# A change to a kernel

A Trainium2 kernel in raw Bass. Each change is traced through the code before it is run; then its result is given, and at the end why.

## The inputs

From the reference program:

~~~python
kernel_name = 'mk_gnn_resnorm_d4_gnn_r32_c1c59d'
~~~

The reference program's inputs, by name, type and shape:

~~~text
x: float32 [3125, 64]
src: int32 [53125]
dst: int32 [53125]
edge_weight: float32 [53125]
edge_weight1: float32 [53125, 1]
node_vec1: float32 [3125, 1]
L0_gnn_W1: float32 [64, 64]
L0_gnn_b1: float32 [64]
L0_gnn_W2: float32 [64, 64]
L0_gnn_b2: float32 [64]
L1_gnn_eW1: float32 [129, 128]
L1_gnn_eb1: float32 [128]
L1_gnn_eW2: float32 [128, 128]
L1_gnn_eb2: float32 [128]
L1_gnn_nW1: float32 [192, 128]
L1_gnn_nb1: float32 [128]
L1_gnn_nW2: float32 [128, 64]
L1_gnn_nb2: float32 [64]
L2_gnn_W1: float32 [64, 1]
L2_gnn_W2: float32 [64, 1]
L2_gnn_W3: float32 [64, 64]
L2_gnn_W4: float32 [64, 192]
L3_gnn_W: float32 [11, 64, 64]
L3_gnn_bias: float32 [64]
~~~

## The kernel

This version passes the check below. Parts that the changes do not touch are left out, as marked.

~~~python
import math
import numpy as np
import concourse.bass as bass
from concourse import mybir
from contextlib import ExitStack, contextmanager
F32, BF16, I32 = mybir.dt.float32, mybir.dt.bfloat16, mybir.dt.int32
ALU = mybir.AluOpType
ACT = mybir.ActivationFunctionType
X = mybir.AxisListType.X
P = 128
V, E, D, H = 3125, 53125, 64, 128
NB = 25
B = V // NB
CH = E // B
W = 18
# ... lines 16 to 20 left out
KMAX = 10
REC = 8
DUP = 4
WP = 7
STEP = 96
DIAG = 108
ST = 20
# ... lines 28 to 35 left out
        self.eng, self.sem, self.base, self.n = eng, sem, 0, 0
# ... lines 37 to 40 left out
    def wait(self):
        self.eng.wait_ge(self.sem, self.base + self.n)
def in_pairs(eng, count, body, last=0):
# ... lines 44 to 52 left out
def place_edges(nc, a, c, t):
    with ExitStack() as s:
        sb = lambda n, sh, d: s.enter_context(nc.sbuf_tensor(n, sh, d))
        sem = lambda n: s.enter_context(nc.semaphore(n))
# ... lines 57 to 167 left out
        d1, keyed, totals, chained, ranked, hit_ready, hit_used, slotted, placed_in, counted2, cast, cut = map(sem, (
            "place_step", "keyed", "totals", "chained", "ranked", "hit_ready", "hit_used", "slotted", "placed_in",
            "placed_sum", "weights_cast", "weights_cut"))
        SET = 5
        wins = ((0, 13), (13, NB))
        with nc.Block() as block:
            @block.vector
            def _(dve):
# ... lines 176 to 193 left out
                for g in range(0, NB, SET):
                    some, half = slice(g * W, (g + SET) * W), slice(g * W // 2, (g + SET) * W // 2)
# ... lines 196 to 268 left out
            def _(pe):
# ... lines 270 to 277 left out
                for b in range(NB):
# ... lines 279 to 281 left out
                    mine = oh[:, b * W:(b + 1) * W, :]
# ... lines 283 to 329 left out
        HOT = 11
# ... lines 331 to 338 left out
        with nc.Block() as block:
# ... lines 340 to 381 left out
            def _(act):
# ... lines 383 to 387 left out
                def body(b, k):
                    act.wait_ge(stage_set, b + 1)
                    act.wait_ge(act_ready, b)
                    for j in range(HOT, W):
                        last = nc.scalar.activation(away[:, j - HOT, :], c.iota1_bf[:], ACT.Abs,
                                                    bias=stage[:, k, j - HOT:j - HOT + 1], scale=-1.0)
# ... lines 394 to 401 left out
def edge_tables(nc, c, t, slots):
    with ExitStack() as s:
        sb = lambda n, sh, d: s.enter_context(nc.sbuf_tensor(n, sh, d))
        sem = lambda n: s.enter_context(nc.semaphore(n))
# ... lines 406 to 415 left out
        with nc.Block() as block:
# ... lines 417 to 440 left out
            def _(pe):
                for bank, (lo, hi) in enumerate(held):
                    for i in range(lo, hi):
                        f, j = divmod(i, 5)
                        if f == 0:
                            pe.wait_ge(packed, 2)
                            some = t.dense[:, 5 * j:5 * j + 5, :].rearrange("p c t -> p (c t)")
                        elif i < NB:
                            pe.wait_ge(tabbed, f)
                            some = tab[:, f - 1, 5 * j:5 * j + 5, :].rearrange("p c b -> p (c b)")
                        else:
                            pe.wait_ge(overs, 1)
                            some = over[:]
# ... lines 454 to 466 left out
def l0_inputs(nc, ctx, t):
    sb = lambda n, sh, d: ctx.enter_context(nc.sbuf_tensor(f"L0_{n}", sh, d))
    sem = lambda n: ctx.enter_context(nc.semaphore(f"L0_{n}"))
    l = Bag()
    l.W1, l.W2, l.b1, l.b2 = sb("W1", [B, D], F32), sb("W2", [P, D], F32), sb("b1", [D, 1], F32), sb("b2", [B, D], F32)
    l.groups = [range(g, min(g + 6, NB)) for g in range(0, NB, 6)]
    xa = t.xa[:].rearrange("p b d -> p (b d)")
# ... lines 474 to 477 left out
def load_xT(sp, a, l, g):
    lo, hi = l.groups[g][0] * B, (l.groups[g][-1] + 1) * B
    sp.dma_start(l.xT[g % 2][0:D, 0:hi - lo], a["xT"][:, lo:hi]).then_inc(l.xT_in[g % 2], 16)
def l1_weights(nc, ctx):
    sb = lambda n, sh, d: ctx.enter_context(nc.sbuf_tensor(f"L1_{n}", sh, d))
# ... lines 483 to 487 left out
    w.w_in = ctx.enter_context(nc.semaphore("L1_weights_in"))
# ... lines 489 to 499 left out
def count_matrices(nc, a, c, t, m2_d, rows_d, l0):
    with ExitStack() as s:
        sb = lambda n, sh, d: s.enter_context(nc.sbuf_tensor(n, sh, d))
        sem = lambda n: s.enter_context(nc.semaphore(n))
        pb = lambda n: s.enter_context(nc.psum_tensor(n, [P, 512], F32))
        NG, NU, EV, MV = len(GROUPS), 3, 7, 6
# ... lines 506 to 519 left out
        src1 = t.src1[:].rearrange("p (c b) -> p c b", b=NB)
        dst1 = t.dst1[:].rearrange("p (c b) -> p c b", b=NB)
        wparts = t.wparts[:].rearrange("p k (c b) -> p k c b", b=NB)
        with nc.Block() as block:
# ... lines 524 to 534 left out
            def _(dve):
# ... lines 536 to 550 left out
                def one_hots(k, g):
                    n, u = 2 * len(GROUPS[g]), min(g // 2, NU - 1)
                    lo = 8 * g - 16 * u
# ... lines 554 to 637 left out
            def _(sp):
# ... lines 639 to 644 left out
                def send_rows(u, m):
                    some, cut = slice(u * NB + m, (u + 1) * NB, 4), STEP * m % P
# ... lines 647 to 670 left out
        last = nc.tensor.matmul(ps[:, 0:3 * D], mat[0:B, kb, ob * B:ob * B + P],
                                parts[:, kb].rearrange("p r d -> p (r d)"), start=(kb == 0), stop=(kb == NB - 1))
    return last
def split(nc, S, parts, src, rest):
    S(nc.vector.tensor_copy(parts(0), src))
    S.wait()
    S(nc.vector.tensor_tensor(rest, src, parts(0), ALU.subtract))
    S.wait()
    S(nc.vector.tensor_copy(parts(1), rest))
    S.wait()
    return nc.vector.tensor_tensor(parts(2), rest, parts(1), ALU.subtract)
# ... lines 682 to 684 left out
def normalize(nc, dve, S, y, stats, mv, std, rstd, out, var_ready, std_ready, counted=0, known=0, chunks=1,
              chunk_done=None):
    S.wait()
    for b in range(counted, NB):
        S(nc.vector.bn_stats(stats[:, b, :], y[:, b, :]))
    S.wait()
    for b in range(known, NB):
        last = nc.vector.bn_aggr(mv[:, b, :], stats[:, b, :])
    last.then_inc(var_ready, 1)
    dve.wait_ge(var_ready, 1)
    S(nc.vector.tensor_tensor(y[:], y[:], mv[:, :, 0:1].broadcast_to([B, NB, D]), ALU.subtract))
    dve.wait_ge(std_ready, 1)
    S(nc.vector.reciprocal(rstd[:], std[:]))
    S.wait()
    for blocks in halves(chunks):
        last = nc.vector.tensor_tensor(out[:, blocks], y[:, blocks], rstd[:, blocks].unsqueeze(2).broadcast_to(
            [B, blocks.stop - blocks.start, D]), ALU.mult)
        if chunk_done:
            last.then_inc(chunk_done, 1)
    return last
def roots(nc, act, c, mv, std, var_ready, std_ready):
    act.wait_ge(var_ready, 1)
    nc.scalar.activation(std[:], mv[:, :, 1], ACT.Sqrt, bias=c.eps[0:B, :]).then_inc(std_ready, 1)
def norm_buffers(sb):
    return (sb("bn", [B, NB, 6], F32), sb("mean_var", [B, NB, 2], F32), sb("std", [B, NB], F32),
            sb("rstd", [B, NB], F32))
# ... lines 711 to 713 left out
def gcn_layers(nc, a, c, t, l0, l1):
    with ExitStack() as s:
        sb = lambda n, sh, d: s.enter_context(nc.sbuf_tensor(f"L0_{n}", sh, d))
        sem = lambda n: s.enter_context(nc.semaphore(f"L0_{n}"))
        pb = lambda n: s.enter_context(nc.psum_tensor(f"L0_{n}", [P, 512], F32))
        parts = [sb(f"gparts{i}", [B, NB, 3, D], BF16) for i in range(2)]
        xT, W1, W2, b1, b2, groups = l0.xT, l0.W1, l0.W2, l0.b1, l0.b2, l0.groups
        small_in, x_in, xT_in = l0.small_in, l0.x_in, l0.xT_in
        rest = sb("rest", [B, 6, D], F32)
        sumr = [sb(f"sumr{i}", [B, D], F32) for i in range(2)]
        hT = [sb(f"hT{i}", [P, B], F32) for i in range(2)]
        bn, mv, std, rstd = norm_buffers(sb)
        psT, psZ = ([pb(f"{n}{i}") for i in range(2)] for n in ("psT", "psZ"))
# ... lines 727 to 729 left out
        zeroed, h_ready, parts_ready, sums, summed, turned, relued, z_ready, step, xb, y2, var, root = map(
            sem, ("zeroed", "h_ready", "parts_ready", "sums_ready", "sum_kept",
                  "turned", "hidden_ready", "z_ready", "gcn_step", "x_bias", "rows_done", "var_ready", "std_ready"))
        y = t.xa
        chunks = [slice(lo, hi) for lo, hi in ((0, 8), (8, 16), (16, 23), (23, NB))]
        with nc.Block() as block:
# ... lines 736 to 831 left out
            def _(dve):
# ... lines 833 to 863 left out
                ends = [blocks.stop - 1 for blocks in chunks]
                def take_stats(b):
                    S(nc.vector.bn_stats(bn[:, b, :], y[:, b, :]))
                    S.wait()
                    last = nc.vector.bn_aggr(mv[:, b, :], bn[:, b, :])
                    if b in ends:
                        last.then_inc(var, 1)
                    else:
                        S(last)
                def scale_rows(i):
                    blocks = chunks[i]
                    some = [B, blocks.stop - blocks.start, D]
# ... lines 876 to 901 left out
def edge_network(nc, a, c, t, rows_d, m2_d, w, l2):
    HOT, DENSE = NC * P, ST * P
    EG = [list(range(g, g + 4)) for g in range(0, ST, 4)]
    def windows_of(g):
        for cc in range(NB):
            lo, hi = max(STEP * cc, 4 * P * g), min(STEP * cc + P, 4 * P * (g + 1), (ST - 1) * P)
# ... lines 908 to 911 left out
    with ExitStack() as s:
        sb = lambda n, sh, d: s.enter_context(nc.sbuf_tensor(f"L1_{n}", sh, d))
        sem = lambda n: s.enter_context(nc.semaphore(f"L1_{n}"))
        pb = lambda n: s.enter_context(nc.psum_tensor(f"L1_{n}", [P, 512], F32))
# ... lines 916 to 923 left out
        eb1, nb1, nb2, wd, eb2, w_in = w.eb1, w.nb1, w.nb2, w.wd, w.eb2, w.w_in
# ... lines 925 to 942 left out
        bn, mv, std, rstd = kept_norm_buffers(t)
        ps_pre, ps_z2, ps_agg = ([pb(f"{n}{i}") for i in range(2)] for n in ("ps_pre", "ps_z2", "ps_agg"))
        ps_n, ps_p = pb("ps_n"), pb("ps_p")
        zeroed, mix_clear, turned, x1t_ready, q_ps, q_cast, q_cut, q_done, prep, wd_set, q_tail = map(sem, (
# ... lines 947 to 956 left out
        NG = len(EG)
# ... lines 958 to 1047 left out
        with nc.Block() as block:
# ... lines 1049 to 1072 left out
            def _(pe):
# ... lines 1074 to 1076 left out
                def layer1(b, k, g):
                    bank, lo, hi = (k * NG + g) % 2, 4 * P * g, 4 * P * (g + 1)
# ... lines 1079 to 1152 left out
            def _(act):
                def stage_x(b, k):
                    nc.scalar.copy(xs[k][:], x1T[:, bass.ds(b * B, B)]).then_inc(xs_ready, 1)
# ... lines 1156 to 1169 left out
                def mid_part(b, k, g):
                    act.wait_ge(cut, done(b, g))
                    nc.scalar.copy(e2_parts[buf(k, g)][:, 1, :], e2[buf(k, g)][:]).then_inc(mid_done, 1)
                def keep_agg(b, k):
                    act.wait_ge(seg_done, NG * b + NG)
                    act.wait_ge(n1_ready, b + 1)
                    nc.scalar.copy(aggs[k][:], ps_agg[k][:, 0:B]).then_inc(agg_ready, 1)
                def node_silu(b, k):
# ... lines 1178 to 1180 left out
                    nc.scalar.activation(z1[:], ps_n[:, 0:B], ACT.Silu, bias=nb1[:]).then_inc(z1_ready, 1)
# ... lines 1182 to 1207 left out
            def _(dve):
                S = Steps(dve, step)
                def split_p(b, k):
# ... lines 1211 to 1214 left out
                    dve.wait_ge(step, 3 * b)
                    v = nc.vector
                    v.tensor_copy(pp[k][:, 0, :], ps_p[0:B, 0:H]).then_inc(step, 1)
                    dve.wait_ge(step, 3 * b + 1)
                    v.tensor_tensor(rest[0:B, 0:H], ps_p[0:B, 0:H], pp[k][:, 0, :], ALU.subtract).then_inc(step, 1)
                    dve.wait_ge(step, 3 * b + 2)
                    v.tensor_copy(pp[k][:, 1, :], rest[0:B, 0:H]).then_inc(step, 1)
                    dve.wait_ge(step, 3 * b + 3)
                    v.tensor_tensor(pp[k][:, 2, :], rest[0:B, 0:H], pp[k][:, 1, :], ALU.subtract).then_inc(p_ready, 1)
                def take_stats(b):
                    dve.wait_ge(out_kept, b + 2)
                    row = lambda x: x[:, bass.ds(b, 1), :].rearrange("p o d -> p (o d)")
                    nc.vector.bn_stats(row(bn), row(t.xa)).then_inc(stats, 1)
# ... lines 1228 to 1233 left out
                def rows_to_hot(b, k):
                    if not first(b):
                        dve.wait_ge(hot_ready, NG * (b - 1) + 1)
                    nc.vector.tensor_copy(
                        codes[k][:], t.dense[:, bass.ds(b, 1), :].rearrange("p o t -> p (o t)").unsqueeze(2)
                        .broadcast_to([P, ST, DUP])).then_inc(staged, 1)
# ... lines 1240 to 1245 left out
                def add_bias(b, k, g):
# ... lines 1247 to 1250 left out
                    nc.vector.tensor_tensor(
                        e2[buf(k, g)][:].rearrange("p (i h) -> p i h", h=H),
                        ps_z2[bank][:].rearrange("p (i h) -> p i h", h=H),
                        eb2[:].unsqueeze(1).broadcast_to([P, len(tiles), H]), ALU.add).then_inc(biased, 1)
                def cut_high(b, k, g):
                    e = e2[buf(k, g)][:]
                    dve.wait_ge(silu2_done, done(b, g))
                    nc.vector.tensor_tensor(e, e, e2_parts[buf(k, g)][:, 0, :], ALU.subtract).then_inc(cut, 1)
                def cut_mid(b, k, g):
                    part = e2_parts[buf(k, g)]
                    dve.wait_ge(mid_done, done(b, g))
                    nc.vector.tensor_tensor(part[:, 2, :], e2[buf(k, g)][:], part[:, 1, :], ALU.subtract
                                            ).then_inc(split_done, 1)
# ... lines 1264 to 1301 left out
                for g in (NG - 2, NG - 1):
                    cut_high(z, 0, g)
# ... lines 1304 to 1306 left out
                    cut_mid(z, 0, g)
                dve.wait_ge(stats, NB - 1)
                for b in range(NB - 1):
                    nc.vector.bn_aggr(mv[:, b, :], bn[:, b, :])
                keep_out(NB - 1, 0)
                take_stats(NB - 1)
                dve.wait_ge(stats, NB)
                nc.vector.bn_aggr(mv[:, NB - 1, :], bn[:, NB - 1, :])
def l2_weights(nc, ctx):
    sb = lambda n, sh, d: ctx.enter_context(nc.sbuf_tensor(f"L2_{n}", sh, d))
# ... lines 1317 to 1320 left out
    w.w_in, w.tail_in = (ctx.enter_context(nc.semaphore(n)) for n in ("L2_weights_in", "L2_tail_in"))
    return w
def load_l2_weights(sp, a, w):
    n = "L2_gnn_"
    for out_, in_ in ((w.W3T[0:D], a["W3T"]), (w.W4a[:], a["W4T"][0:D]), (w.W4b[:], a["W4T"][D:2 * D]),
                      (w.mix[0:D, 0:D], a["W4T"][2 * D:3 * D]), (w.w1c[:], a[n + "W1"]), (w.w2c[:], a[n + "W2"]),
                      (w.mix[D:D + 2, D:2 * D], a[n + "W1"].rearrange("d o -> (d o)").partition_broadcast(2))):
        sp.dma_start(out_, in_).then_inc(w.w_in, 16)
def message_layer(nc, a, c, t, m2_d, l2):
    with ExitStack() as s:
        sb = lambda n, sh, d: s.enter_context(nc.sbuf_tensor(f"L2_{n}", sh, d))
        sem = lambda n: s.enter_context(nc.semaphore(f"L2_{n}"))
        pb = lambda n: s.enter_context(nc.psum_tensor(f"L2_{n}", [P, 512], F32))
        parts = sb("parts", [B, NB, 3, D], BF16)
        base = sb("base", [B, NB, D], F32)
        x2T = [sb(f"x2T{i}", [P, 4 * B], F32) for i in range(2)]
        feat = sb("feat", [P, V], F32)
# ... lines 1338 to 1354 stand in the diff
            @block.sync
            def _(sp):
                sp.wait_ge(feat_clear, 1)
                sp.dma_start(feat[D:D + 2, :], a["node_vec1"].partition_broadcast(2)).then_inc(nv_in, 16)
                for i in range(HEAD + 3, NB):
                    for to, of in spans(t.mat[:, i, :], m2_d[i]):
                        sp.dma_start(to, of).then_inc(l2.tail_in, 16)
            @block.gpsimd
            def _(pool):
                nc.gpsimd.memset(feat[D:P], 0.0).then_inc(feat_clear, 1)
                for i in range(2):
                    nc.gpsimd.memset(x2T[i][D:P], 0.0).then_inc(zeroed, 1)
            @block.scalar
            def _(act):
                nc.scalar.activation(std[:], mv[:, :, 1], ACT.Sqrt, bias=c.eps[0:B, :]).then_inc(x2_root, 1)
                def keep_columns(g):
                    n = len(groups[g])
                    act.wait_ge(turned, g + 1)
                    if g >= 2:
                        act.wait_ge(hmu_ps, g - 1)
                    nc.scalar.copy(x2T[g % 2][0:D, 0:n * B].rearrange("p (b n) -> p b n", n=B),
                                   psT[g % 2][0:D, 0:n * P].rearrange("p (b n) -> p b n", n=P)[:, :, 0:B]
                                   ).then_inc(x2t, 1)
                def node_values(g):
                    nv = feat[D:D + 2, cols(g)]
                    nc.scalar.activation(nv, nv, ACT.Relu, scale=c.sign[D:D + 2, :]).then_inc(nv_set, 1)
                keep_columns(0)
                keep_columns(1)
                for g, blocks in enumerate(groups):
                    if 1 < g + 1 < len(groups):
                        keep_columns(g + 1)
                    act.wait_ge(hmu_ps, g + 1)
                    nc.scalar.activation(feat[0:D, cols(g)], psM[g % 2][0:D, 0:len(blocks) * B], ACT.Relu
                                         ).then_inc(hmut, 1)
                    if g == 0:
                        act.wait_ge(nv_in, 16)
# ... lines 1391 to 1397 stand in the diff
                    pe.wait_ge(x2_set, g + 1)
                    if g >= 2:
                        pe.wait_ge(x2t, g - 1)
                    for i, b in enumerate(groups[g]):
                        last = nc.tensor.transpose(psT[g % 2][0:D, i * P:i * P + B], t.xb[:, b, :], c.ident[0:B, 0:B])
                    last.then_inc(turned, 1)
# ... lines 1404 to 1411 left out
                def hidden(g):
                    n = len(groups[g])
# ... lines 1414 to 1418 left out
                pe.wait_ge(zeroed, 2)
                hidden(0)
                pe.wait_ge(g_set, 1)
                for g, blocks in enumerate(groups):
                    k, n = g % 2, len(blocks)
                    if g + 2 < len(groups):
                        turn(g + 2)
                    if g + 1 < len(groups):
                        hidden(g + 1)
                    if g >= 2:
                        pe.wait_ge(parts_ready, g - 1)
# ... lines 1430 to 1437 left out
                pe.wait_ge(parts_ready, len(groups))
                for b in range(NB):
                    if b >= 2:
                        pe.wait_ge(kept, b - 1)
                    spread(pe, nc, t.mat, b, parts, psT[b % 2]).then_inc(sums, 1)
            @block.vector
            def _(dve):
                S = Steps(dve, step)
                v = nc.vector
                def scale_rows(g):
                    blocks = slice(groups[g][0], groups[g][-1] + 1)
                    some = [B, len(groups[g]), D]
                    S(v.tensor_tensor(t.xa[:, blocks], t.xa[:, blocks], mv[:, blocks, 0:1].broadcast_to(some),
                                      ALU.subtract))
                    if g == 0:
                        dve.wait_ge(x2_root, 1)
                        S(v.reciprocal(rstd[:], std[:]))
                    S.wait()
                    v.tensor_tensor(t.xb[:, blocks], t.xa[:, blocks], rstd[:, blocks].unsqueeze(2).broadcast_to(some),
# ... lines 1457 to 1466 left out
                for g in range(2, len(groups)):
                    scale_rows(g)
                S(v.reduce_sum(we[:], t.wsum[:, :, 0:6].rearrange("p b (s r) -> p b s r", r=3), X))
# ... lines 1470 to 1473 left out
                v.tensor_copy(mix[D:D + 2, 0:D], psG[D:D + 2, 128:128 + D]).then_inc(g_set, 1)
                for g, blocks in enumerate(groups):
                    n, b = len(blocks), blocks[0]
                    dve.wait_ge(z_ps, g + 1)
                    S(v.tensor_copy(base[:, b:b + n, :], z_of(g)[:, :, D:2 * D]))
                    if g:
# ... lines 1480 to 1485 stand in the diff
                    dve.wait_ge(sums, b + 1)
                    if b >= 1:
                        dve.wait_ge(kept, b)
                    S(v.reduce_sum(r, psT[b % 2][0:B, 0:3 * D].rearrange("p (r d) -> p d r", r=3), X))
                    S.wait()
                    for i in range(2):
                        S(v.scalar_tensor_tensor(r, ge[:, i, :], we[:, b, i:i + 1], r, ALU.mult, ALU.add))
                        S.wait()
                    S(v.scalar_tensor_tensor(r, r, 0.0, base[:, b, :], ALU.max, ALU.add))
# ... lines 1495 to 1505 stand in the diff
        sem = lambda n: s.enter_context(nc.semaphore(f"L3_{n}"))
        pb = lambda n: s.enter_context(nc.psum_tensor(f"L3_{n}", [P, 512], F32))
# ... lines 1508 to 1516 stand in the diff
        rest = [spare[:, D:2 * D], spare[:, 2 * D:3 * D]]
# ... lines 1518 to 1536 stand in the diff
        with nc.Block() as block:
            @block.sync
            def _(sp):
                sp.dma_start(Wk[0:D], a["L3_gnn_W"].rearrange("k i o -> i k o")).then_inc(w_in, 16)
                sp.dma_start(bias[:], a["L3_gnn_bias"].partition_broadcast(B)).then_inc(w_in, 16)
                rows = out.rearrange("(b p) d -> p b d", p=B)
                for i, blocks in enumerate(chunks):
                    sp.wait_ge(written, i + 1)
                    sp.dma_start(rows[:, blocks], t.xb[:, blocks]).then_inc(stored, 16)
                sp.wait_ge(stored, 16 * len(chunks))
            @block.gpsimd
            def _(pool):
                nc.gpsimd.memset(Wk[D:P], 0.0).then_inc(zeroed, 1)
                nc.gpsimd.memset(x3T[D:P], 0.0).then_inc(zeroed, 1)
# ... lines 1551 to 1578 stand in the diff
                    stage(KMAX - 4 - it)
                for i, blocks in enumerate(chunks):
                    act.wait_ge(var, i + 1)
                    nc.scalar.activation(std[:, blocks], mv[:, blocks, 1], ACT.Sqrt, bias=c.eps[0:B, :]
                                         ).then_inc(root, 1)
            @block.tensor
            def _(pe):
                def turn(g):
                    if g >= 2:
                        pe.wait_ge(x3t, g - 1)
# ... lines 1589 to 1611 stand in the diff
                    for b in [NB - 1] + list(range(NB - 1)):
                        last = nc.tensor.matmul(product_of(b), x3T[:, b * B:(b + 1) * B], wk[:], start=True,
                                                stop=True)
                        if b in (NB - 1, NB - 2):
                            last.then_inc(xw_ready, 1)
                def term(it, src):
                    for b in range(NB):
                        ps = psA[(NB * src + b) % 2]
                        pe.wait_ge(bank_free, NB * it + b + 1)
                        if b == 0 and src == 0:
                            pe.wait_ge(last_kept, it + 2)
                        for kb in range(NB):
                            if b == 0:
                                pe.wait_ge(parts_ready, NB * it + kb + 1)
                            last = nc.tensor.matmul(ps[:, 0:3 * D], t.mat[0:B, kb, b * B:b * B + P],
                                                    parts[src][:, kb].rearrange("p r d -> p (r d)"),
                                                    start=(kb == 0), stop=(kb == NB - 1))
                        last.then_inc(sums, 1)
                for it in range(0, KMAX, 2):
                    products(it)
                    term(it, 0)
                    term(it + 1, 1)
            @block.vector
            def _(dve):
                S = Steps(dve, step)
# ... lines 1637 to 1663 stand in the diff
                def less(b, src):
                    half = slice((1 - src) * D, (2 - src) * D)
                    v.tensor_tensor(diff[b % 2][:], (product_of(b) if b < NB - 1 else x_last)[:, half], y[:, b, :],
                                    ALU.subtract).then_inc(xw_used, 1)
                def term(it, src):
                    S.base, S.n = start + NB * PER * it, 0
                    if src == 0:
                        dve.wait_ge(xw_ready, it + 1)
                        for i in range(2):
                            v.tensor_copy(x_last[:, i * D:(i + 1) * D], product_of(NB - 1)[:, i * D:(i + 1) * D]
                                          ).then_inc(last_kept, 1)
                        dve.wait_ge(xw_ready, it + 2)
                        dve.wait_ge(last_kept, it + 2)
                    less(0, src)
                    for b in range(NB):
                        k = b % 2
                        ps, r, d, e = psA[(NB * src + b) % 2], sumr[k][:], diff[k][:], rest[k][:]
                        p = lambda i: parts[1 - src][:, b, i, :]
                        u, mine = y[:, b, :], some[:, b:b + 1]
                        dve.wait_ge(sums, NB * it + b + 2)
                        dve.wait_ge(parts_ready, NB * it + NB + b)
                        v.reduce_sum(r, ps[0:B, 0:3 * D].rearrange("p (r d) -> p d r", r=3), X).then_inc(bank_free, 1)
                        if b + 1 < NB:
                            less(b + 1, src)
                        dve.wait_ge(bank_free, NB * it + b + 3)
                        dve.wait_ge(xw_used, NB * it + b + 2)
                        S(v.scalar_tensor_tensor(u, r, scale2[:, b:b + 1], d, ALU.mult, ALU.add))
                        S.wait()
                        S(v.tensor_scalar(p(0), u, mine, None, ALU.mult))
                        S.wait()
                        S(v.scalar_tensor_tensor(e, u, mine, p(0), ALU.mult, ALU.subtract))
# ... lines 1695 to 1697 left out
                        v.tensor_tensor(p(2), e, p(1), ALU.subtract).then_inc(parts_ready, 1)
                    assert S.n == NB * PER
                def scale_rows(i):
                    blocks = chunks[i]
                    n = blocks.stop - blocks.start
                    dve.wait_ge(var, i + 1)
                    S(v.tensor_tensor(y[:, blocks], y[:, blocks], mv[:, blocks, 0:1].broadcast_to([B, n, D]),
                                      ALU.subtract))
                    dve.wait_ge(root, i + 1)
# ... lines 1707 to 1710 left out
                def last_term(it, src):
                    S.base, S.n = start + NB * PER * it, 0
                    ends = [blocks.stop - 1 for blocks in chunks]
                    less(0, src)
                    for b in range(NB):
                        k = b % 2
                        ps, r, d, u = psA[(NB * src + b) % 2], sumr[k][:], diff[k][:], y[:, b, :]
                        dve.wait_ge(sums, NB * it + b + 2)
                        if b == 0:
                            dve.wait_ge(parts_ready, NB * it + NB)
                        S.wait()
                        v.reduce_sum(r, ps[0:B, 0:3 * D].rearrange("p (r d) -> p d r", r=3), X).then_inc(bank_free, 1)
                        if b + 1 < NB:
                            less(b + 1, src)
                        dve.wait_ge(bank_free, NB * it + b + 3)
                        dve.wait_ge(xw_used, NB * it + b + 2)
# ... lines 1727 to 1733 left out
                        if b in ends:
                            aggr.then_inc(var, 1)
# ... lines 1736 to 1755 left out
        sb = lambda n, sh, d: s.enter_context(nc.sbuf_tensor(f"{name}_{n}", sh, d))
# ... lines 1757 to 1806 left out
        sb = lambda n, sh, d: s.enter_context(nc.sbuf_tensor(f"EN_{n}", sh, d))
# ... lines 1808 to 1890 left out
def node_product(nc, name, g, terms, out, bias):
    with ExitStack() as s:
# ... lines 1893 to 1899 left out
        staged, turned, rows_t, product, kept = s.enter_context(cleared_semaphores(
# ... lines 1901 to 1940 left out
def add_and_normalize(nc, name, c, g, x, y):
    with ExitStack() as s:
        step, var, root = s.enter_context(cleared_semaphores(nc, name, "norm_step", "var_ready", "std_ready"))
# ... lines 1944 to 1952 left out
def any_order(nc, a, c, x, y, out):
    with ExitStack() as s:
        sb = lambda n, sh, d: s.enter_context(nc.sbuf_tensor(f"any_{n}", sh, d))
# ... lines 1956 to 1962 left out
        g.bn, g.mv, g.std, g.rstd = norm_buffers(sb)
# ... lines 1964 to 1966 left out
        nothing = sb("nothing", [B, H], F32)
# ... lines 1968 to 2047 left out
        with cleared_semaphores(nc, "any_L2_step", "step") as (step,), nc.Block() as block:
# ... lines 2049 to 2060 left out
        with cleared_semaphores(nc, "any_he_step", "step") as (step,), nc.Block() as block:
# ... lines 2062 to 2070 left out
        some, dinv = sb("some", [B, NB], F32), sb("dinv", [B, NB], F32)
        root_deg = sb("root_deg", [B, NB], F32)
        with cleared_semaphores(nc, "any_msg", "step", "root") as (step, droot), nc.Block() as block:
            @block.vector
            def _(dve):
                S, v = Steps(dve, step), nc.vector
                deg = acc[:, :, D + 2]
# ... lines 2078 to 2086 left out
                dve.wait_ge(droot, 1)
# ... lines 2088 to 2091 left out
            def _(act):
                act.wait_ge(step, 1)
                nc.scalar.activation(root_deg[:], dinv[:], ACT.Sqrt).then_inc(droot, 1)
        add_and_normalize(nc, "any_L2n", c, g, x, y)
        each = dinv[:].unsqueeze(2).broadcast_to([B, NB, D])
        node_product(nc, "any_L3y", g, [(x, tb("Wk")[:, KMAX, :])], y, nothing[:, 0:D])
        for k in range(KMAX - 1, -1, -1):
# ... lines 2099 to 2105 left out
            with cleared_semaphores(nc, f"any_term{k}", "step") as (step,), nc.Block() as block:
                @block.vector
                def _(dve):
                    S, v = Steps(dve, step), nc.vector
                    S(v.tensor_tensor(hx[:], acc[:, :, 0:D], each, ALU.mult))
                    S(v.tensor_tensor(hmu[:], hmu[:], y[:], ALU.subtract))
                    S.wait()
                    v.tensor_tensor(y[:], hx[:], hmu[:], ALU.add)
        with nc.Block() as block:
            @block.vector
            def _(dve):
                nc.vector.tensor_tensor(y[:], y[:], wide(tb("bias")[:]), ALU.add)
# ... lines 2118 to 2121 left out
def program(nc, a, out):
    with ExitStack() as ctx:
        sb = lambda n, sh, d: ctx.enter_context(nc.sbuf_tensor(n, sh, d))
# ... lines 2125 to 2127 left out
        c.row1, c.sign = sb("row1", [P, 1], F32), sb("sign", [P, 1], F32)
        c.ident, c.ident_bf = sb("ident", [P, P], F32), sb("ident_bf", [P, P], BF16)
        c.placed_i = sb("placed_i", [1, 1], I32)
        c.eps = sb("eps", [P, 1], F32)
        t.src1 = sb("src1", [P, NT], F32)
        t.dense = sb("dense", [P, NB, ST], BF16)
# ... lines 2134 to 2139 stand in the diff
        with ExitStack() as right:
            t.dst1 = right.enter_context(nc.sbuf_tensor("dst1", [P, NT], F32, side="right"))
            t.wparts = right.enter_context(nc.sbuf_tensor("wparts", [P, WP, NT], BF16, side="right"))
            with nc.sbuf_tensor("slots", [P, NB, NC * REC], BF16) as slots:
                t.slots = slots
                place_edges(nc, a, c, t)
# ... lines 2146 to 2161 left out
            with nc.Else():
                any_order(nc, a, c, t.xb, t.xa, out)
# ... lines 2164 to 2186 left out
~~~

## The check

Each version is built for the chip and then run in the instruction-level simulator with its race detector on. The run must end, and the outputs must be finite and agree with the reference within bounds. A version can fail by a data race, a semaphore race, a deadlock, NaN or inf, wrong values, a read of memory that it has not written, or a refusal by the build. The simulator fills memory that was never written with NaN and refuses most reads of bytes that still belong to an earlier tile.

## Change 1, to the kernel above

~~~diff
--- before.py
+++ after.py
@@ -1338,17 +1338,18 @@
         mix, W3T, W4a, W4b, w1c, w2c = l2.mix, l2.W3T, l2.W4a, l2.W4b, l2.w1c, l2.w2c
         w1pm, w2pm, ge = sb("w1pm", [D, D + 2], F32), sb("w2pm", [D, 2, B], F32), sb("ge", [B, 2, D], F32)
         we = sb("we", [B, NB, 2], F32)
-        sumr = [sb(f"sumr{i}", [B, D], F32) for i in range(2)]
+        sumr = [sb("sumr0", [B, D], F32), t.dense[0:B].rearrange("p b t -> p (b t)").bitcast(F32)[:, 0:D]]
         rest = t.src1[0:B, 10 * NB:10 * NB + 4 * D].rearrange("p (b d) -> p b d", d=D)
         bn, mv, std, rstd = kept_norm_buffers(t)
         psT, psM, psZ = ([pb(f"{n}{i}") for i in range(2)] for n in ("psT", "psM", "psZ"))
         psG = pb("psG")
         (feat_clear, zeroed, nv_in, x2_root, x2_set, turned, x2t, hmu_ps, hmut, z_ps, parts_ready, nv_set, w_set, g_ps, g_set, sums,
-         kept, var, root, step) = map(sem, (
+         kept, var, root, centred, x3_set, deg_set, droot, deg_step, step) = map(sem, (
              "feat_clear", "zeroed", "nv_in", "x2_root", "x2_set", "x2_turned", "x2T_ready", "hmu_product", "hmuT_ready", "z_product",
              "parts_ready", "nv_set", "w_parts", "g_product", "g_set", "sums_ready", "rows_kept", "var_ready",
-             "std_ready", "msg_step"))
+             "std_ready", "centred", "x3_set", "deg_set", "deg_root", "degrees_done", "msg_step"))
         groups = [range(g, min(g + 4, NB)) for g in range(0, NB, 4)]
+        chunks = [slice(lo, hi) for lo, hi in ((0, 6), (6, 12), (12, 18), (18, 23), (23, NB))]
         cols = lambda g: slice(groups[g][0] * B, (groups[g][-1] + 1) * B)
         z_of = lambda g: psZ[g % 2][0:B, 0:len(groups[g]) * 2 * D].rearrange("p (b d) -> p b d", d=2 * D)
         with nc.Block() as block:
@@ -1391,7 +1392,20 @@
                         node_values(0)
                     if g + 1 < len(groups):
                         node_values(g + 1)
-                roots(nc, act, c, mv, std, var, root)
+                act.wait_ge(deg_set, 1)
+                nc.scalar.activation(t.root_deg[:], t.scale2[:], ACT.Sqrt).then_inc(droot, 1)
+                act.wait_ge(deg_step, 1)
+                for i, blocks in enumerate(chunks):
+                    act.wait_ge(var, i + 1)
+                    nc.scalar.activation(std[:, blocks], mv[:, blocks, 1], ACT.Sqrt, bias=c.eps[0:B, :]
+                                         ).then_inc(root, 1)
+                    act.wait_ge(centred, i + 1)
+                    for b in range(blocks.start, blocks.stop):
+                        last = nc.scalar.mul(t.xb[:, b, :], t.xa[:, b, :], rstd[:, b:b + 1])
+                    last.then_inc(x3_set, 1)
+                    act.wait_ge(x3_set, i + 1)
+                    for b in range(blocks.start, blocks.stop):
+                        nc.scalar.mul(t.xa[:, b, :], t.xb[:, b, :], t.scale[:, b:b + 1])
             @block.tensor
             def _(pe):
                 def turn(g):
@@ -1480,6 +1494,29 @@
                         dve.wait_ge(parts_ready, g)
                     split(nc, S, lambda r: parts[:, b:b + n, r, :], z_of(g)[:, :, 0:D], rest[:, 0:n, :]
                           ).then_inc(parts_ready, 1)
+                deg = t.wsum[:, :, WP - 1]
+                S(v.tensor_scalar(t.some[:], deg, 0.0, None, ALU.is_gt))
+                v.tensor_scalar(t.scale2[:], deg, 1.0, None, ALU.max).then_inc(deg_set, 1)
+                dve.wait_ge(droot, 1)
+                S(v.reciprocal(t.scale2[:], t.scale2[:]))
+                v.reciprocal(t.scale[:], t.root_deg[:]).then_inc(deg_step, 1)
+                ends = [blocks.stop - 1 for blocks in chunks]
+                def take_stats(b):
+                    S(v.bn_stats(bn[:, b, :], t.xa[:, b, :]))
+                    S.wait()
+                    last = v.bn_aggr(mv[:, b, :], bn[:, b, :])
+                    if b in ends:
+                        last.then_inc(var, 1)
+                    else:
+                        S(last)
+                def centre(i):
+                    blocks = chunks[i]
+                    dve.wait_ge(var, i + 1)
+                    S(v.tensor_tensor(t.xa[:, blocks], t.xa[:, blocks], mv[:, blocks, 0:1].broadcast_to(
+                        [B, blocks.stop - blocks.start, D]), ALU.subtract))
+                    dve.wait_ge(root, i + 1)
+                    S.wait()
+                    v.reciprocal(rstd[:, blocks], std[:, blocks]).then_inc(centred, 1)
                 dve.wait_ge(parts_ready, len(groups))
                 for b in range(NB):
                     r = sumr[b % 2][:]
@@ -1495,11 +1532,13 @@
                     S.wait()
                     v.scalar_tensor_tensor(t.xa[:, b, :], r, 0.0, t.xb[:, b, :], ALU.max, ALU.add).then_inc(kept, 1)
                     if b >= 1:
-                        S(v.bn_stats(bn[:, b - 1, :], t.xa[:, b - 1, :]))
-                    if b >= 2:
-                        S(v.bn_aggr(mv[:, b - 2, :], bn[:, b - 2, :]))
+                        dve.wait_ge(kept, b)
+                        take_stats(b - 1)
+                    if b >= 2 and b - 2 in ends:
+                        centre(ends.index(b - 2))
                 dve.wait_ge(kept, NB)
-                normalize(nc, dve, S, t.xa, bn, mv, std, rstd, t.xb, var, root, NB - 1, NB - 2)
+                take_stats(NB - 1)
+                centre(len(chunks) - 1)
 def polynomial_layer(nc, a, c, t, out):
     with ExitStack() as s:
         sb = lambda n, sh, d: s.enter_context(nc.sbuf_tensor(f"L3_{n}", sh, d))
@@ -1508,9 +1547,8 @@
         parts = [sb(f"parts{i}", [B, NB, 3, D], BF16) for i in range(2)]
         x3T = sb("x3T", [P, V], F32)
         Wk, bias, w_in = sb("Wk", [P, KMAX + 1, D], F32), sb("bias", [B, D], F32), sem("weights_in")
-        some, root_deg, scale = sb("some", [B, NB], F32), sb("root_deg", [B, NB], F32), sb("scale", [B, NB], F32)
+        some, root_deg, scale2 = t.some, t.root_deg, t.scale2
         wk = sb("wk", [P, 2 * D], F32)
-        safe, scale2 = sb("safe", [B, NB], F32), sb("scale2", [B, NB], F32)
         sumr = [sb(f"sumr{i}", [B, D], F32) for i in range(2)]
         spare = t.dense[0:B].rearrange("p b t -> p (b t)").bitcast(F32)
         diff = [sb("diff0", [B, D], F32), spare[:, 0:D]]
@@ -1518,19 +1556,21 @@
         old = lambda lo, hi: t.src1[0:B, lo * NB:hi * NB].rearrange("p (b s) -> p b s", s=hi - lo)
         bn, mv = old(0, 6), old(6, 8)
         std, rstd = t.src1[0:B, 8 * NB:9 * NB], t.src1[0:B, 9 * NB:10 * NB]
-        scaled = t.src1[0:B, 10 * NB:10 * NB + 4 * D].rearrange("p (b d) -> p b d", d=D)
-        x_last = t.src1[0:B, 10 * NB + 4 * D:10 * NB + 6 * D]
+        scaled = [t.src1[0:B, i * 4 * D:(i + 1) * 4 * D].rearrange("p (b d) -> p b d", d=D) for i in range(2)]
+        x_last = t.src1[0:B, 8 * D:10 * D]
         psA = [pb(f"psA{i}") for i in range(2)]
         psX = [pb(f"psX{i}") for i in range(6)]
         psT, psY = psX[0:2], psX[2:4]
         product_of = lambda b: (psX[b // 4][0:B, b % 4 * 2 * D:(b % 4 + 1) * 2 * D] if b < 24 else
                                 psA[0][0:B, 256:256 + 2 * D])
-        (zeroed, turned, x3t, wk_set, wk_staged, last_kept, deg_set, droot, scaled_in, y_ps, parts_ready, sums, bank_free, xw_ready, xw_used, var,
+        (zeroed, turned, x3t, wk_set, wk_staged, last_kept, masked, y_kept, cut, mid_done, y_ps, parts_ready, sums, bank_free, xw_ready, xw_used, var,
          root, step, written, stored) = map(sem, (
-             "zeroed", "x3_turned", "x3T_ready", "Wk_scaled", "wk_staged", "last_kept", "deg_set", "deg_root", "x3_scaled", "y_product", "parts_ready",
+             "zeroed", "x3_turned", "x3T_ready", "Wk_scaled", "wk_staged", "last_kept", "masked", "y_kept", "high_cut", "mid_done", "y_product", "parts_ready",
              "sums_ready", "bank_read", "xw_ready", "xw_used", "var_ready", "std_ready", "poly_step", "out_written",
              "out_stored"))
         groups = [range(g, min(g + 4, NB)) for g in range(0, NB, 4)]
+        blocks_of = lambda g: slice(groups[g][0], groups[g][-1] + 1)
+        y_of = lambda g: psY[g % 2][0:B, 0:len(groups[g]) * D].rearrange("p (b d) -> p b d", d=D)
         y = t.xa
         PER = 4
         chunks = [slice(lo, hi) for lo, hi in ((0, 6), (6, 12), (12, 18), (18, 23), (23, NB))]
@@ -1551,28 +1591,45 @@
             @block.scalar
             def _(act):
                 scale_weights = lambda k: nc.scalar.mul(Wk[0:D, k, :], Wk[0:D, k, :], 1.0 / math.factorial(k))
-                act.wait_ge(zeroed, 2)
-                act.wait_ge(deg_set, 1)
-                nc.scalar.activation(root_deg[:], safe[:], ACT.Sqrt).then_inc(droot, 1)
-                for g, blocks in enumerate(groups):
-                    n = len(blocks)
-                    if g == 2:
-                        act.wait_ge(w_in, 32)
-                        scale_weights(KMAX).then_inc(wk_set, 1)
-                    act.wait_ge(turned, g + 1)
-                    nc.scalar.copy(x3T[0:D, 4 * g * B:(4 * g + n) * B].rearrange("p (b n) -> p b n", n=B),
-                                   psT[g % 2][0:D, 0:n * P].rearrange("p (b n) -> p b n", n=P)[:, :, 0:B]
-                                   ).then_inc(x3t, 1)
-                for k in range(1, KMAX):
-                    last = scale_weights(k)
-                last.then_inc(wk_set, 1)
                 def stage(first):
                     for i in range(2):
                         nc.scalar.copy(wk[:, i * D:(i + 1) * D],
                                        Wk[:, bass.ds(first + i, 1), :].rearrange("p o d -> p (o d)")
                                        ).then_inc(wk_staged, 1)
+                def keep_columns(g):
+                    n = len(groups[g])
+                    act.wait_ge(turned, g + 1)
+                    nc.scalar.copy(x3T[0:D, 4 * g * B:(4 * g + n) * B].rearrange("p (b n) -> p b n", n=B),
+                                   psT[g % 2][0:D, 0:n * P].rearrange("p (b n) -> p b n", n=P)[:, :, 0:B]
+                                   ).then_inc(x3t, 1)
+                def keep_y(g):
+                    act.wait_ge(y_ps, g + 1)
+                    nc.scalar.copy(y[:, blocks_of(g), :], y_of(g)).then_inc(y_kept, 1)
+                def mid_part(g):
+                    act.wait_ge(cut, g + 1)
+                    nc.scalar.copy(parts[0][:, blocks_of(g), 1, :], scaled[g % 2][:, 0:len(groups[g]), :]
+                                   ).then_inc(mid_done, 1)
+                keep_columns(0)
+                act.wait_ge(w_in, 32)
+                scale_weights(KMAX).then_inc(wk_set, 1)
+                keep_columns(1)
+                for k in (KMAX - 2, KMAX - 1):
+                    last = scale_weights(k)
+                last.then_inc(wk_set, 1)
+                for g in range(len(groups)):
+                    if g + 2 < len(groups):
+                        keep_columns(g + 2)
+                    if g >= 1:
+                        mid_part(g - 1)
+                    keep_y(g)
                 act.wait_ge(wk_set, 2)
+                act.wait_ge(zeroed, 2)
                 stage(KMAX - 2)
+                mid_part(len(groups) - 1)
+                for k in range(1, KMAX - 2):
+                    last = scale_weights(k)
+                last.then_inc(wk_set, 1)
+                act.wait_ge(wk_set, 3)
                 with act.Fori(0, KMAX - 2, 2) as it:
                     it = it.with_bounds(min_val=0, max_val=KMAX - 4)
                     act.wait_ge(sums, NB * it + NB + 1)
@@ -1589,23 +1646,24 @@
                     for i, b in enumerate(groups[g]):
                         last = nc.tensor.transpose(psT[g % 2][0:D, i * P:i * P + B], y[:, b, :], c.ident[0:B, 0:B])
                     last.then_inc(turned, 1)
-                pe.wait_ge(zeroed, 2)
-                pe.wait_ge(scaled_in, 1)
                 turn(0)
                 turn(1)
+                pe.wait_ge(zeroed, 2)
                 pe.wait_ge(wk_set, 1)
                 for g, blocks in enumerate(groups):
                     if g + 2 < len(groups):
                         turn(g + 2)
                     pe.wait_ge(x3t, g + 1)
                     if g >= 2:
-                        pe.wait_ge(parts_ready, 4 * (g - 1))
+                        pe.wait_ge(masked, g - 1)
+                        pe.wait_ge(y_kept, g - 1)
                     for i, b in enumerate(blocks):
                         last = nc.tensor.matmul(psY[g % 2][0:B, i * D:(i + 1) * D], x3T[:, b * B:(b + 1) * B],
                                                 Wk[:, KMAX, :], start=True, stop=True)
                     last.then_inc(y_ps, 1)
                 pe.sem_inc(sums, 1)
-                pe.wait_ge(parts_ready, NB)
+                pe.wait_ge(masked, len(groups))
+                pe.wait_ge(y_kept, len(groups))
                 def products(it):
                     pe.wait_ge(wk_staged, it + 2)
                     pe.wait_ge(xw_used, NB * it + 1)
@@ -1637,27 +1695,28 @@
                 v = nc.vector
                 dve.sem_inc(bank_free, 2)
                 dve.sem_inc(xw_used, 1)
-                deg = t.wsum[:, :, WP - 1]
-                S(v.tensor_scalar(some[:], deg, 0.0, None, ALU.is_gt))
-                v.tensor_scalar(safe[:], deg, 1.0, None, ALU.max).then_inc(deg_set, 1)
-                dve.wait_ge(droot, 1)
-                S(v.reciprocal(scale2[:], safe[:]))
-                S(v.reciprocal(scale[:], root_deg[:]))
-                S.wait()
-                v.tensor_tensor(y[:], t.xb[:], scale[:].unsqueeze(2).broadcast_to([B, NB, D]), ALU.mult
-                                ).then_inc(scaled_in, 1)
-                for g, blocks in enumerate(groups):
-                    n, b = len(blocks), blocks[0]
+                def cut_high(g):
+                    n, at, mine = len(groups[g]), scaled[g % 2][:, 0:len(groups[g]), :], blocks_of(g)
                     dve.wait_ge(y_ps, g + 1)
-                    if g:
-                        dve.wait_ge(parts_ready, 4 * g)
-                    y_in = psY[g % 2][0:B, 0:n * D].rearrange("p (b d) -> p b d", d=D)
-                    S(v.tensor_tensor(scaled[:, 0:n, :], y_in, some[:, b:b + n].unsqueeze(2).broadcast_to([B, n, D]),
-                                      ALU.mult))
-                    S(v.tensor_copy(y[:, b:b + n, :], y_in))
+                    if g >= 2:
+                        dve.wait_ge(parts_ready, 4 * (g - 1))
+                    v.tensor_tensor(at, y_of(g), some[:, mine].unsqueeze(2).broadcast_to([B, n, D]), ALU.mult
+                                    ).then_inc(masked, 1)
+                    dve.wait_ge(masked, g + 1)
+                    S(v.tensor_copy(parts[0][:, mine, 0, :], at))
                     S.wait()
-                    split(nc, S, lambda r: parts[0][:, b:b + n, r, :], scaled[:, 0:n, :], scaled[:, 0:n, :]
-                          ).then_inc(parts_ready, n)
+                    v.tensor_tensor(at, at, parts[0][:, mine, 0, :], ALU.subtract).then_inc(cut, 1)
+                def cut_mid(g):
+                    n, at, mine = len(groups[g]), scaled[g % 2][:, 0:len(groups[g]), :], blocks_of(g)
+                    dve.wait_ge(mid_done, g + 1)
+                    dve.wait_ge(cut, g + 1)
+                    v.tensor_tensor(parts[0][:, mine, 2, :], at, parts[0][:, mine, 1, :], ALU.subtract
+                                    ).then_inc(parts_ready, n)
+                for g in range(len(groups)):
+                    cut_high(g)
+                    if g >= 1:
+                        cut_mid(g - 1)
+                cut_mid(len(groups) - 1)
                 dve.wait_ge(w_in, 32)
                 S(v.tensor_tensor(t.xb[:], t.xb[:], bias[:].unsqueeze(1).broadcast_to([B, NB, D]), ALU.add))
                 start = S.n
@@ -2134,6 +2193,7 @@
         t.wsum = sb("wsum", [B, NB, WP], F32)
         rows_d = nc.dram_tensor("rows_d", [5 * NT * P], BF16).ap()
         m2_d = nc.dram_tensor("m2_d", [NB, B, MW], BF16).ap()
+        t.some, t.root_deg, t.scale, t.scale2 = (sb(n, [B, NB], F32) for n in ("some", "root_deg", "scale", "scale2"))
         t.xa, t.xb = sb("xa", [B, NB, D], F32), sb("xb", [B, NB, D], F32)
         t.rows = t.xa[:].rearrange("p b d -> p (b d)").bitcast(BF16).rearrange("p (i r) -> p i r", r=P)
         t.over_rows = t.wsum[:].rearrange("p b w -> p (b w)").bitcast(BF16)[:, 0:P]
~~~

### Trace

1. The hunks in order.
- L2 setup: `sumr[1]` becomes the first D fp32 words of `t.dense`. Five semaphores are added, and `chunks` is added.
- L2 ACT: `roots` is replaced by a degree root, per-chunk Sqrt, `xb = xa*rstd` and `xa = xb*scale`.
- L2 DVE: degree terms into `t.some/scale2/scale`, then `take_stats`, `centre`.
- L3 setup: `some/root_deg/scale2` come from `t`. `scaled` becomes two 256-word pieces of `src1`, and `x_last` moves to 512..640.
- L3 ACT: takes over the `y` copy and the middle part, and splits the weight scaling in three.
- L3 PE: starts transposes at once and waits on `masked` and `y_kept`.
- L3 DVE: `cut_high`/`cut_mid`.
- Program: four [B, NB] tensors.

2. Do the semaphore tuples match their names? L2 has 16 + 9 = 25 targets and 25 strings; `centred, x3_set, deg_set, droot, deg_step, step` meet "centred", "x3_set", "deg_set", "deg_root", "degrees_done", "msg_step". L3 has 21 and 21. Both agree.

3. Are the new views in bounds? `t.dense` holds 25*20 = 500 bf16 = 250 words; 64 are taken. `src1` has NT columns, a multiple of 25 because of its `(c b)` view with b=NB. The old `x_last` reached 250+384 = 634, so NT is at least 650, and 640 fits. `scaled` covers 0..256 and 256..512, clear of `x_last`. It overlaps L3 `bn`, `mv`, `std` and `rstd` (0..250), which the printed code uses only from `last_term` on. By then `parts_ready` has passed `cut_mid`, which itself waited `mid_done`. No live overlap remains.

4. `sumr[1]` in `dense`: the printed part of L2 has no other user of `dense`; L3's spare is in another block. Reuse of `r` at b+2 follows `dve.wait_ge(kept, b)`, with b+2 in place of b, so the reader of trip b is complete. `sumr[b % 2][:]` on a view has the form of `diff[k][:]`.

5. Degrees. DVE writes `some`, then `scale2` with deg_set=1. ACT waits 1, reads `scale2`, writes `root_deg` and raises droot=1. DVE waits it, so the in-place reciprocal of `scale2` is behind both its own writer and the ACT reader. `scale` raises deg_step=1 and ACT waits for it before reading `t.scale`. Can DVE hang on `droot`? ACT first has to finish its group loop, needing `hmu_ps` up to 7. DVE has already passed `z_ps` 7, so PE has issued those products. It advances.

6. Statistics by hand: ends are 5, 11, 17, 22, 24.
- b=1: kept>=1, then `take_stats(0)`: bn_stats, `S.wait()`, bn_aggr.
- b=6: kept>=6, block 5, var=1. b=7: `centre(0)` waits var 1, subtracts, waits root 1, does `S.wait()`, and the reciprocal raises centred=1.
- b=24: block 23, then 22 is in ends, so `centre(3)`. After the loop block 24 gives var=5 and `centre(4)` follows.
Each wait has its increment. var i+1 also implies earlier bn_aggr instructions: those outside ends are stepped, and the next `S.wait()` covers them.

7. ACT in L2 overwrites `t.xb` in chunk 0 while DVE continues. Could DVE still need `xb[0:6]`? Its last read there is trip 5, and kept>=6 preceded var=1. PE transposed `xb` earlier, and ACT itself waited on every `turned`. Then `xa` is overwritten: `act.wait_ge(x3_set, i + 1)` follows the last multiplication of the chunk, and ScalarE is strict FIFO, so the readers are done. DVE's subtraction is behind `centred`. DVE meanwhile touches only later blocks. The multiplier `rstd[:, b:b + 1]` is a [B,1] operand, a form ACTIVATE takes as its scale; whether the `mul` builder takes it is not printed. `std` chunk i was last read by the x2 reciprocal, well before var 1.

8. L3 start: transposes read `y = t.xa`, written by ACT in the former block. The values equal the old `xb*scale`. `keep_columns` writes partitions 0..63 while memset covers 64..127. PE waits `zeroed` 2 before its first matmul, and ACT waits it before `stage`, which reads all the partitions of its `Wk` slices.

9. Weights: KMAX gives wk_set 1, indices 8 and 9 give 2, and `stage(8)` waits 2. Indices 1..7 give 3, which is waited before the loop stages 6 and below. Index 0 needs a factor of 1. All other staged slices are scaled exactly once.

10. The seven-group pipeline.
- g=0: DVE waits y_ps 1, masks, masked=1, copies the high part, cut=1. ACT keeps columns 2, then y(0).
- g=1: DVE masks into `scaled[1]`, cut=2, then `cut_mid(0)` waits mid_done 1, which ACT gives in trip 1; parts_ready=4.
- g=2: DVE needs parts_ready 4 before reusing `scaled[0]`. PE needs masked 1 and y_kept 1 before rewriting psX[2].
- g=6: parts_ready must be 20, from `cut_mid(0..4)`; the last `cut_mid(6)` adds 1, total 25.
ACT trip g needs PE's turn(g+2), which needs x3t g+1, already given, and PE's trip g-1 needs y_kept g-2, also given. No cycle forms.

11. Can `keep_y(g)` write `y` over a transpose input? y_ps g+1 comes after turn(g) on PE; turn(g+2) reads other blocks. Does DVE see ACT's `y` before `less(0)`? PE waits `y_kept` 7 before products, and DVE waits `xw_ready` from those products. That chain closes. The products may overwrite psX[0:4]: x3t 7, masked 7 and y_kept 7 have all been waited for.

12. One PSUM pair remains. DVE's mask and ACT's `keep_y` both read psY[g%2] after y_ps g+1, and nothing orders them. They are two reads of the same bytes, so no value depends on order. The Trainium skill's PSUM page says that two engines on one bank and quadrant at once collide, reads against reads included. On silicon this is a real hazard. For the check, it depends on whether its detector counts two reads; the printed check names a bank conflict without deciding that.

13. Space: four tensors cost 400 B per partition outside the layers. L2 gives back 256 B and L3 drops five such tensors. Place and edge phases grow by 400 B; their totals cannot be formed from the printed lines. Leftover uses of `scale` or `safe` in L3 are absent from the printed lines; 1707 to 1710 and 1727 to 1733 are left out.

14. Weighing: every value path and counter closes. The riskiest new access is ACT's overwrite of `t.xa`, closed by `act.wait_ge(x3_set, i + 1)` together with `centred`. The residual danger is the unordered pair of reads of psY, which would be a bank conflict if counted, and after that space. A pass is the likelier outcome.

Verdict before the run: it passes the check (chance of passing: 66 in 100).

### Result

The version failed with a data race.

~~~text
PsumBankConflict: PSUM bank conflict (core 0): Activation READ(L3_psX2) and the earlier DVE READ(L3_psX2) both use PSUM bank 4, partitions 0-31, and nothing orders them: the earlier instruction is DVE instruction #1803 and engine Activation is only synchronized with DVE instructions through #1802.
Prior Instruction I-16579 : DVE TensorTensor wait:S[L3_y_product]>=1 out=[dt.float32@src1_set:[[650, 125], [1, 256]]] in=[dt.float32@L3_psX2_set:[[512, 125], [1, 256]], dt.float32@some_set:[[25, 125], [1, 4], [0, 64]]] op=AluOpType.mult  update:S[L3_masked]++1
Current Instruction I-9516 : ACT TensorCopy wait:S[L3_y_product]>=1 out=[dt.float32@xa_set:[[1600, 125], [1, 256]]] in=[dt.float32@L3_psX2_set:[[512, 125], [1, 256]]]  update:S[L3_y_kept]++1
~~~

## Trying a fix

Step 12 named this pair. The earlier DVE `TensorTensor` is `cut_high(0)`'s mask and the current ACT `TensorCopy` is `keep_y(0)`; both read `L3_psX2` behind `L3_y_product`>=1 alone. `keep_y` has to wait for `masked` at g+1, which the mask already raises.

~~~diff
--- before.py
+++ after.py
@@ -1605,4 +1605,5 @@
                 def keep_y(g):
                     act.wait_ge(y_ps, g + 1)
+                    act.wait_ge(masked, g + 1)
                     nc.scalar.copy(y[:, blocks_of(g), :], y_of(g)).then_inc(y_kept, 1)
                 def mid_part(g):
~~~

The mask's own increment now precedes the copy for all seven groups, and PE already waits `y_kept` before rewriting the bank. The new risk is a cycle: `cut_high(g)` needs `parts_ready` 4*(g-1), hence `cut_mid(g-2)` and `mid_part(g-2)`, which ACT issues in trip g-1, before `keep_y(g)`. None forms. No memory is added. A fault later in the third layer may still be hidden, but its printed counters close. Chance of passing: 86 in 100.

The patched version passed the check.

The run confirms that this pair was the only fault the check still found; the patched version was not run on a chip. The patch cures the fault: ACT's copy of each group now starts after DVE's mask has completed, by a count that the mask already raises. It gives up the overlap of the two reads of a group and keeps the rest of the change.

## Why change 1 failed

The rule comes from the Trainium skill's PSUM page: two engines may not access one bank and quadrant at once, reads against reads included. Before the change both reads of `y_in` stood on DVE, as a mask followed by `S(v.tensor_copy(y[:, b:b + n, :], y_in))`, so one engine made them.

A chip would be harmed where the reads overlap: the page measured error 1004 and mostly wrong data for a ScalarE read with a VectorE read. This pair was not run on a chip.

The trace in hindsight. Step 12 reached the exact pair and then discounted it. It calls them "two reads of the same bytes, so no value depends on order". That holds only for reads that do not overlap, and nothing kept these two apart: by the page that the step cites, colliding readers mostly get wrong data. The step also says that the printed check names a bank conflict, which is false: the printed check lists a data race and does not mention PSUM banks. The page's rule includes reads against reads, so a failure deserved more weight.

Step 14 ranked this as a "residual danger" behind a likely pass, although the missing order is certain from the code, and `masked` was at hand but not waited for by ACT. Its "every value path and counter closes" is false for the values read from `psY`, though the counters close. Its choice of ACT's overwrite of `t.xa` as the riskiest new access is false too: that access is ordered, and this pair was not.

The recounts in steps 2 and 10 hold. The message's `src1` row of 650 words agrees with step 3's bound. Step 11 checked `y` and the bank's next writer; those orders stand but do not order the two readers.

To carry over. When a change moves a PSUM access, a read included, to another engine, check that a wait for completion orders it against every access by a different engine to the same bank and quadrant. A shared wait on the producing matmul does not order two readers, and the PSUM page counts two engines' accesses to one bank and quadrant at the same time as a collision.
